# A change to a kernel

A Trainium2 kernel in Tile for eight cores. Each change is traced through the code before it is run; then its result is given, and at the end why.

## The inputs

From the reference program:

~~~python
kernel_name = 'mk_flamingo_gated_d1_seqx_r8_4a3276'
~~~

The reference program's inputs, by name, type and shape, before any split over the cores:

~~~text
x: bfloat16 [8, 128, 256]
ctx_2048: bfloat16 [8, 128, 256]
g_xattn: bfloat16 [1]
g_ffn: bfloat16 [1]
L0_xattn_wq: bfloat16 [256, 256]
L0_xattn_bq: bfloat16 [256]
L0_xattn_wkv: bfloat16 [512, 256]
L0_xattn_bkv: bfloat16 [512]
L0_xattn_wp: bfloat16 [256, 256]
L0_xattn_bp: bfloat16 [256]
L0_ffn_gate_weight: bfloat16 [64, 256]
L0_ffn_Wg: bfloat16 [64, 176, 256]
L0_ffn_Wu: bfloat16 [64, 176, 256]
L0_ffn_Wd: bfloat16 [64, 256, 176]
L0_ffn_Sg: bfloat16 [352, 256]
L0_ffn_Su: bfloat16 [352, 256]
L0_ffn_Sd: bfloat16 [256, 352]
~~~

## The kernel

This version passes the check below.

~~~python
import concourse.bass as bass
from concourse import mybir
ACT = mybir.ActivationFunctionType
ALU = mybir.AluOpType
AX = mybir.AxisListType
F32 = mybir.dt.float32
BF = mybir.dt.bfloat16
MAGIC = 12582912.0
NQ, QW = 4, 64
GROUPS = [list(range(8))]
ALL = ("core_a", "core_b", "hbm")
def input_shard_spec():
    return {
        "x": (ALL, None, None),
        "ctx_2048": (ALL, None, None),
        "L0_ffn_Wg": (ALL, None, None),
        "L0_ffn_Wu": (ALL, None, None),
        "L0_ffn_Wd": (ALL, None, None),
    }
def kernel(tc, ins, outs):
    from contextlib import ExitStack
    with ExitStack() as es:
        _body(es, tc, ins, outs)
def _body(es, tc, ins, outs):
    nc = tc.nc
    V, S, G, T = nc.vector, nc.scalar, nc.gpsimd, nc.tensor
    cp = es.enter_context(tc.tile_pool(name="cp", bufs=1))
    wk = es.enter_context(tc.tile_pool(name="wk", bufs=3))
    pA = es.enter_context(tc.tile_pool(name="pA", bufs=4, space=bass.MemoryType.PSUM))
    pB = es.enter_context(tc.tile_pool(name="pB", bufs=2, space=bass.MemoryType.PSUM))
    pC = es.enter_context(tc.tile_pool(name="pC", bufs=2, space=bass.MemoryType.PSUM))
    ET = mybir.EngineType
    es.enter_context(tc.manual_schedule(engines={ET.PE, ET.Activation, ET.DVE, ET.Pool}))
    def bank(pool, dt=F32):
        return pool.tile([128, 512 if dt == F32 else 1024], dt, tag="bank", name="bank")
    def sb(shape, dt, name):
        return cp.tile(shape, dt, name=name)
    def flat(ap):
        return ap.rearrange("p a b -> p (a b)")
    xall = sb([128, 8, 256], BF, "xall")
    gall = sb([128, 8, 8], BF, "gall")
    yr = [sb([128, 8, QW], BF, f"yr{q}") for q in range(NQ)]
    fall = [sb([128, 8, QW], BF, f"fall{q}") for q in range(NQ)]
    shared = [xall[:], gall[:]] + [t[:] for t in yr + fall]
    def exchange(out, in_, acquire=None, **kw):
        sem = next(slots)
        inc = cc.remote_dma_broadcast_einops(out, in_, remote_sem=sem, **kw)
        cc.wait_inc(sem, inc, acquire=[out if acquire is None else acquire])
    ALLGATHER = dict(repeat="R p f -> S p R f")
    ALLTOALL = dict(rearrange="R p S f -> S p R f")
    x_sb = sb([128, 256], BF, "x_sb")
    nc.sync.dma_start(x_sb[:], ins["x"][0])
    ctx_sb = sb([128, 256], BF, "ctx_sb")
    wq_sb = sb([128, 2, 256], BF, "wq_sb")
    nc.scalar.dma_start(wq_sb[:], ins["L0_xattn_wq"].rearrange("(t p) h -> p t h", p=128))
    nc.sync.dma_start(ctx_sb[:], ins["ctx_2048"][0])
    wkv_sb = sb([128, 4, 256], BF, "wkv_sb")
    wkv_r = ins["L0_xattn_wkv"].rearrange("(t p) h -> p t h", p=128)
    nc.scalar.dma_start(wkv_sb[:, 0:2], wkv_r[:, 0:2])
    nc.sync.dma_start(wkv_sb[:, 2:4], wkv_r[:, 2:4])
    S.preload_act_table_set("natural_log_exp_and_others")
    bkv_b = sb([128, 512], BF, "bkv_b")
    nc.sync.dma_start(bkv_b[:], ins["L0_xattn_bkv"][:].unsqueeze(0).broadcast_to([128, 512]))
    wp_sb = sb([128, 2, 256], BF, "wp_sb")
    nc.sync.dma_start(wp_sb[:], ins["L0_xattn_wp"].rearrange("(t p) h -> p t h", p=128))
    bp_b = sb([128, 256], BF, "bp_b")
    nc.sync.dma_start(bp_b[:], ins["L0_xattn_bp"][:].unsqueeze(0).broadcast_to([128, 256]))
    gate_sb = sb([64, 256], BF, "gate_sb")
    nc.sync.dma_start(gate_sb[:], ins["L0_ffn_gate_weight"][:, :])
    gg = sb([128, 2], BF, "gg")
    nc.sync.dma_start(gg[:, 0:1], ins["g_xattn"][:].unsqueeze(0).broadcast_to([128, 1]))
    nc.sync.dma_start(gg[:, 1:2], ins["g_ffn"][:].unsqueeze(0).broadcast_to([128, 1]))
    bpT = sb([128, 2], BF, "bpT")
    nc.sync.dma_start(bpT[:], ins["L0_xattn_bp"].rearrange("(t p) -> p t", p=128))
    sg_sb = sb([88, 4, 256], BF, "sg_sb")
    su_sb = sb([88, 4, 256], BF, "su_sb")
    sd_sb = sb([128, 2, 352], BF, "sd_sb")
    nc.sync.dma_start(sg_sb[:], ins["L0_ffn_Sg"].rearrange("(t p) h -> p t h", p=88))
    nc.sync.dma_start(su_sb[:], ins["L0_ffn_Su"].rearrange("(t p) h -> p t h", p=88))
    nc.sync.dma_start(sd_sb[:], ins["L0_ffn_Sd"].rearrange("(t p) m -> p t m", p=128))
    wT = {n: sb([128, 2, 1408], BF, "wT" + n) for n in "gu"}
    wdT = [sb([128, 1, 2048], BF, f"wdT{b}") for b in range(2)]
    for n in "gu":
        nc.sync.dma_start_transpose(out=wT[n][:], in_=ins["L0_ffn_W" + n].rearrange("e m h -> (e m) h"))
    wd_r = ins["L0_ffn_Wd"].rearrange("e h m -> (e h) m")
    for b in range(2):
        nc.sync.dma_start_transpose(out=wdT[b][:], in_=wd_r[:, 48 * b : 48 * b + 128])
    ident = sb([128, 128], BF, "ident")
    tri0 = sb([128, 128], BF, "tri0")
    tri = sb([128, 128], BF, "tri")
    G.memset(ident[:], 1.0)
    G.affine_select(out=ident[:], in_=ident[:], compare_op=ALU.is_equal, fill=0.0, base=0,
                    pattern=[[-1, 128]], channel_multiplier=1)
    bq_sb = sb([128, 2], BF, "bq_sb")
    nc.gpsimd.dma_start(bq_sb[:], ins["L0_xattn_bq"].rearrange("(t p) -> p t", p=128))
    iota = sb([128, 96], BF, "iota")
    identf = sb([128, 128], F32, "identf")
    hbuf = [sb([128, 2, 128], BF, f"hbuf{i}") for i in range(3)]
    def pool_constants():
        G.tensor_copy(identf[:], ident[:])
        G.iota(iota[:], pattern=[[1, 96]], base=1, channel_multiplier=0, allow_small_or_imprecise_dtypes=True)
        G.memset(tri0[:], 1.0)
        G.affine_select(out=tri0[:], in_=tri0[:], compare_op=ALU.is_gt, fill=0.0, base=0,
                        pattern=[[1, 128]], channel_multiplier=-1)
        G.tensor_scalar(tri[:], ident[:], -1024.0, None, ALU.mult)
        G.tensor_tensor(tri[:], tri[:], tri0[:], ALU.add)
        for t in hbuf:
            G.memset(t[:], 0.0)
    ones = sb([128, 128], BF, "ones")
    V.memset(ones[:], 1.0)
    avg = sb([128, 128], BF, "avg")
    V.memset(avg[:], 1.0 / 128.0)
    hm = sb([128, 2], F32, "hm")
    V.memset(hm[:, 0:1], 0.0)
    V.memset(hm[:, 1:2], 1.0)
    for g in range(4):
        V.memset(hm[32 * g : 32 * g + 16, 0:1], 1.0)
        V.memset(hm[32 * g : 32 * g + 16, 1:2], 0.0)
    msk = sb([128, 9, 8], BF, "msk")
    V.memset(msk[:, 8], 0.0)
    off = sb([128, 9, 8], BF, "off")
    V.memset(off[:], 1024.0)
    V.memset(off[0:1], 1152.0)
    V.memset(off[:, 8], 0.0)
    eps = sb([128, 1], F32, "eps")
    V.memset(eps[:], 1e-5)
    mg = sb([128, 2], F32, "mg")
    V.memset(mg[:, 0:1], MAGIC)
    V.memset(mg[:, 1:2], -MAGIC)
    vaug = sb([128, 16, 17], BF, "vaug")
    V.memset(vaug[:], 1.0)
    def layer_norm_stats(src, tag):
        st = sb([128, 6], F32, "st" + tag)
        V.bn_stats(st[:], src)
        mv = sb([128, 2], F32, "mv" + tag)
        V.bn_aggr(mv[:], st[:])
        rstd = sb([128, 1], F32, "rstd" + tag)
        S.activation(rstd[:], mv[:, 1:2], ACT.Ln, bias=eps[:])
        S.activation(rstd[:], rstd[:], ACT.Exp, scale=-0.5)
        return mv, rstd
    def w_amax(w, name):
        a = sb([128, 2], F32, name + "_amax")
        V.tensor_reduce(a[:], w[:], AX.X, ALU.max, apply_absolute_value=True)
        return a
    def w_scales(a, name):
        s = sb([128, 2], F32, name + "_s")
        V.tensor_scalar(s[:], a[:], 1.0 / 127.0, 1e-8, ALU.mult, ALU.max)
        inv = sb([128, 2], F32, name + "_inv")
        V.reciprocal(inv[:], s[:])
        return s, inv
    def evac(dst, src, eng):
        if eng is S:
            S.activation(dst, src, ACT.Copy)
        else:
            V.tensor_copy(dst, src)
    def warm(n, w=512, ps=None):
        ps = bank(pA) if ps is None else ps
        for _ in range(n):
            T.matmul(ps[:, 0:w], lhsT=ones[:], rhs=ones[:].unsqueeze(1).broadcast_to([128, w // 128, 128]), start=True, stop=True)
    def transposes(ps, blocks):
        for o, src in blocks:
            p, w = src.shape
            T.transpose(ps[0:w, o : o + p], src, ident[0:p, 0:p])
    warm(6)
    mv, rstd = layer_norm_stats(x_sb[:], "a")
    psct = bank(pC, BF)
    for k in range(2):
        T.transpose(psct[:, k * 128 : (k + 1) * 128], ctx_sb[:, k * 128 : (k + 1) * 128], ident[:])
    pswk = bank(pB, BF)
    transposes(pswk, [((k * 2 + c) * 128, wkv_sb[:, c, k * 128 : (k + 1) * 128]) for k in range(2) for c in range(2)])
    pswv = bank(pB, BF)
    transposes(pswv, [((k * 2 + c) * 128, wkv_sb[:, 2 + c, k * 128 : (k + 1) * 128]) for k in range(2) for c in range(2)])
    warm(2, 256)
    s_wq, inv_wq = w_scales(w_amax(wq_sb, "wq"), "wq")
    xc = sb([128, 256], F32, "xc")
    V.tensor_scalar(xc[:], x_sb[:], mv[:, 0:1], rstd[:], ALU.subtract, ALU.mult)
    wq_t = sb([128, 2, 256], F32, "wq_t")
    wqi = sb([128, 2, 256], BF, "wqi")
    ctxT = sb([128, 2, 128], BF, "ctxT")
    wkT = sb([128, 2, 256], BF, "wkT")
    S.activation(wq_t[:, 0], wq_sb[:, 0], ACT.Identity, scale=inv_wq[:, 0:1], bias=mg[:, 0:1])
    G.tensor_scalar(wq_t[:, 1], wq_sb[:, 1], inv_wq[:, 1:2], MAGIC, ALU.mult, ALU.add)
    S.activation(flat(ctxT[:]), psct[:, 0:256], ACT.Copy)
    S.activation(wqi[:, 0], wq_t[:, 0], ACT.Identity, bias=mg[:, 1:2])
    G.tensor_scalar(wqi[:, 1], wq_t[:, 1], MAGIC, 1.0, ALU.subtract, ALU.mult)
    S.activation(flat(wkT[:]), pswk[:, 0:512], ACT.Copy)
    pool_constants()
    amax = sb([128, 1], F32, "amax1")
    V.tensor_reduce(amax[:], xc[:], AX.X, ALU.max, apply_absolute_value=True)
    s_wq4 = sb([128, 2], F32, "s_wq4")
    V.tensor_scalar(s_wq4[:], s_wq[:], 0.25, None, ALU.mult)
    s1 = sb([128, 1], F32, "s1")
    V.tensor_scalar(s1[:], amax[:], 1.0 / 127.0, 1e-8, ALU.mult, ALU.max)
    inv1 = sb([128, 1], F32, "inv1")
    V.reciprocal(inv1[:], s1[:])
    xt = sb([128, 256], F32, "xt")
    V.tensor_scalar(xt[:], xc[:], inv1[:], MAGIC, ALU.mult, ALU.add)
    bq4 = sb([128, 2], F32, "bq4")
    V.tensor_scalar(bq4[:], bq_sb[:], 0.25, None, ALU.mult)
    xdq = sb([128, 256], BF, "xdq")
    V.tensor_scalar(xdq[:], xt[:], MAGIC, s1[:], ALU.subtract, ALU.mult)
    pswq = bank(pC, BF)
    for c in range(2):
        transposes(pswq, [((k * 2 + c) * 128, wqi[:, c, k * 128 : (k + 1) * 128]) for k in range(2)])
    psk = [bank(pA), bank(pA)]
    def keys(i):
        for c in range(2):
            for k in range(2):
                T.matmul(psk[i][:, c * 128 : (c + 1) * 128], lhsT=wkT[:, k, c * 128 : (c + 1) * 128], rhs=ctxT[:, k, :],
                         start=(k == 0), stop=False)
            T.matmul(psk[i][:, c * 128 : (c + 1) * 128], lhsT=bkv_b[:, c * 128 : (c + 1) * 128], rhs=avg[:],
                     start=False, stop=True)
    wqT = sb([128, 2, 256], BF, "wqT")
    S.activation(flat(wqT[:]), pswq[:, 0:512], ACT.Copy)
    keys(0)
    psxd = bank(pB, BF)
    for k in range(2):
        T.transpose(psxd[:, k * 128 : (k + 1) * 128], xdq[:, k * 128 : (k + 1) * 128], ident[:])
    keys(1)
    k2 = sb([128, 2, 2, 128], BF, "k2")
    psk_v = [t[:, 0:256].rearrange("p (c f) -> p c f", c=2) for t in psk]
    xdqT = sb([128, 2, 128], BF, "xdqT")
    V.tensor_copy(flat(xdqT[:]), psxd[:, 0:256])
    S.activation(k2[:, :, 1], psk_v[1], ACT.Copy, scale=hm[:, 1:2])
    V.tensor_scalar(k2[:, :, 0], psk_v[0], hm[:, 0:1], None, ALU.mult)
    psq = [bank(pA), bank(pA)]
    for c in range(2):
        for k in range(2):
            T.matmul(psq[c][:, 0:128], lhsT=wqT[:, k, c * 128 : (c + 1) * 128], rhs=xdqT[:, k, :], start=(k == 0), stop=(k == 1))
    qT = [sb([128, 128], BF, f"qT{c}") for c in range(2)]
    V.tensor_scalar(qT[0][:], psq[0][:, 0:128], s_wq4[:, 0:1], bq4[:, 0:1], ALU.mult, ALU.add)
    S.activation(qT[1][:], psq[1][:, 0:128], ACT.Identity, scale=s_wq4[:, 1:2], bias=bq4[:, 1:2])
    wvT = sb([128, 2, 256], BF, "wvT")
    S.activation(flat(wvT[:]), pswv[:, 0:512], ACT.Copy)
    warm(4, 256)
    wp_amax = w_amax(wp_sb, "wp")
    pss = [None] * 4
    pst = [None] * 4
    negmax = sb([128, 4, 4], BF, "negmax")
    pT = sb([128, 4, 4, 128], BF, "pT")
    tg = sb([128, 2], F32, "tg")
    for g in range(4):
        pss[g] = bank(pA)
        for c in range(2):
            sl = slice(32 * g, 32 * g + 32)
            T.matmul(pss[g][:, c * 256 : (c + 1) * 256], lhsT=qT[c][sl, :], rhs=k2[sl, c].rearrange("p r f -> p (r f)"),
                     start=True, stop=True)
    psv = bank(pB)
    def scores_t(g, pool):
        pst[g] = bank(pool)
        sl = slice(32 * g, 32 * g + 32)
        for i in range(4):
            c, r = i // 2, i % 2
            T.matmul(pst[g][:, i * 128 : (i + 1) * 128], lhsT=k2[sl, c, r, :], rhs=qT[c][sl, :], start=(i == 0), stop=False)
    scores_t(0, pC)
    scores_t(1, pC)
    scores_t(2, pB)
    def rowmax(g, eng=V):
        eng.tensor_reduce(negmax[:, g], pss[g][:, :].rearrange("p (a b) -> p a b", b=128), AX.X, ALU.max, negate=True)
    def exps(g):
        for i in range(4):
            T.matmul(pst[g][:, i * 128 : (i + 1) * 128], lhsT=negmax[:, g, i : i + 1].broadcast_to([128, 128]), rhs=ident[:],
                     start=False, stop=(i == 3))
        S.activation(pT[:, g].rearrange("p a b -> p (a b)"), pst[g][:, :], ACT.Exp)
    def pv(pso, g):
        for i in range(4):
            h = 8 * (i // 2) + 2 * g + i % 2
            T.matmul(pso[:, h * 17 : (h + 1) * 17], lhsT=pT[:, g, i, :], rhs=vaug[:, h, :], start=True, stop=True)
    s_wp = sb([128, 2], F32, "s_wp")
    inv_wp = sb([128, 2], F32, "inv_wp")
    wp_t = sb([128, 2, 256], F32, "wp_t")
    wpi = sb([128, 2, 256], F32, "wpi")
    gsum = sb([64, 1], F32, "gsum")
    gc = sb([64, 256], F32, "gc")
    S.activation(gc[:], gate_sb[:], ACT.Copy, scale=1.0 / 256.0, accum_out=gsum[:])
    S.activation(gc[:], gate_sb[:], ACT.Identity, scale=-1.0, bias=gsum[:])
    G.tensor_scalar(s_wp[:], wp_amax[:], 1.0 / 127.0, 1e-8, ALU.mult, ALU.max)
    for k in range(2):
        T.matmul(psv[:, 0:256], lhsT=ctxT[:, k, :], rhs=wvT[:, k, :], start=(k == 0), stop=False)
    T.matmul(psv[:, 0:256], lhsT=ident[:], rhs=bkv_b[:, 256:512], start=False, stop=True)
    S.activation(vaug[:, :, 0:16], psv[:, 0:256].rearrange("p (h d) -> p h d", d=16), ACT.Copy)
    rowmax(0)
    exps(0)
    rowmax(1)
    V.reciprocal(inv_wp[:], s_wp[:])
    for c in range(2):
        G.tensor_scalar(wp_t[:, c], wp_sb[:, c], inv_wp[:, c : c + 1], MAGIC, ALU.mult, ALU.add)
    cc = es.enter_context(tc.collective(replica_groups=GROUPS, shared_outs=shared, sems=2 + 2 * NQ))
    slots = iter(cc.sems)
    exps(1)
    scores_t(3, pA)
    rowmax(2)
    exps(2)
    psg = bank(pB)
    for k in range(2):
        T.transpose(psg[:, k * 64 : (k + 1) * 64], gc[:, k * 128 : (k + 1) * 128], identf[0:64, 0:64])
    rowmax(3)
    exps(3)
    psoA = bank(pA)
    pv(psoA, 0)
    pv(psoA, 1)
    pv(psoA, 2)
    for c in range(2):
        V.tensor_scalar(wpi[:, c], wp_t[:, c], MAGIC, s_wp[:, c : c + 1], ALU.subtract, ALU.mult)
    S.activation(tg[:], gg[:], ACT.Exp, scale=2.0)
    gateT = sb([128, 2, 64], F32, "gateT")
    S.activation(flat(gateT[:]), psg[:, 0:128], ACT.Copy, scale=-1.0)
    gate2 = sb([128, 2, 2, 64], BF, "gate2")
    S.activation(gate2[:, :, 0], gateT[:], ACT.Copy)
    pswp = bank(pC)
    def wp_transpose(c):
        for k in range(2):
            T.transpose(pswp[:, (k * 2 + c) * 128 : (k * 2 + c + 1) * 128], wpi[:, c, k * 128 : (k + 1) * 128], identf[:])
    wp_transpose(0)
    psoB = bank(pA)
    pv(psoB, 3)
    wp_transpose(1)
    wpT = sb([128, 2, 256], BF, "wpT")
    S.activation(flat(wpT[:]), pswp[:, :], ACT.Copy)
    psw2 = bank(pC)
    for k in range(2):
        for t in range(2):
            T.matmul(psw2[:, k * 64 : (k + 1) * 64], lhsT=wpi[:, t, k * 128 : (k + 1) * 128], rhs=gateT[:, t],
                     start=(t == 0), stop=(t == 1))
    w2 = sb([128, 2, 2, 64], BF, "w2")
    psw2_v = psw2[:, 0:128].rearrange("p (k e) -> p k e", k=2)
    S.activation(w2[:, :, 0], psw2_v, ACT.Copy)
    psxt = bank(pB, BF)
    for k in range(2):
        T.transpose(psxt[:, k * 128 : (k + 1) * 128], x_sb[:, k * 128 : (k + 1) * 128], ident[:])
    xT = sb([128, 2, 128], BF, "xT")
    S.activation(flat(xT[:]), psxt[:, 0:256], ACT.Copy)
    wbank = bank(pA)
    psxg = bank(pB)
    warm(1, 512, wbank)
    rs = sb([128, 2, 8], F32, "rs")
    o_sb = sb([128, 2, 8, 16], F32, "o_sb")
    so = sb([128, 2], F32, "so")
    def recip(pso, q0, q1):
        o_v = pso[:, 0:272].rearrange("p (c q d) -> p c q d", c=2, d=17)
        V.reciprocal(rs[:, :, q0:q1].unsqueeze(3), o_v[:, :, q0:q1, 16:17])
    def normalise(pso, q0, q1):
        o_v = pso[:, 0:272].rearrange("p (c q d) -> p c q d", c=2, d=17)
        V.tensor_tensor(o_sb[:, :, q0:q1], o_v[:, :, q0:q1, 0:16],
                        rs[:, :, q0:q1].unsqueeze(3).broadcast_to([128, 2, q1 - q0, 16]), ALU.mult)
    def absmax(q0, q1, i):
        V.tensor_reduce(so[:, i : i + 1], o_sb[:, :, q0:q1], AX.XYZ, ALU.max, apply_absolute_value=True)
    recip(psoA, 0, 6)
    V.tensor_tensor(gate2[:, :, 1], gateT[:], gate2[:, :, 0], ALU.subtract)
    normalise(psoA, 0, 6)
    V.tensor_scalar(tg[:], tg[:], 1.0, None, ALU.add)
    recip(psoB, 6, 8)
    absmax(0, 6, 0)
    normalise(psoB, 6, 8)
    V.tensor_scalar(so[:, 0:1], so[:, 0:1], 1e-8 * 127.0, None, ALU.max)
    absmax(6, 8, 1)
    V.reciprocal(tg[:], tg[:])
    V.tensor_scalar(so[:, 0:1], so[:, 0:1], so[:, 1:2], 1.0 / 127.0, ALU.max, ALU.mult)
    V.tensor_scalar(tg[:], tg[:], -2.0, 1.0, ALU.mult, ALU.add)
    invo = sb([128, 1], F32, "invo")
    V.reciprocal(invo[:], so[:, 0:1])
    sotg = sb([128, 1], F32, "sotg")
    V.tensor_tensor(sotg[:], so[:, 0:1], tg[:, 0:1], ALU.mult)
    ot = sb([128, 256], F32, "ot")
    V.tensor_scalar(ot[:], o_sb[:].rearrange("p c q d -> p (c q d)"), invo[:], MAGIC, ALU.mult, ALU.add)
    for n, src in enumerate((xT[:, 0], xT[:, 1], bpT[:, 0:1].broadcast_to([128, 128]), bpT[:, 1:2].broadcast_to([128, 128]))):
        for i in range(2):
            T.matmul(psxg[:, n // 2 * 64 : n // 2 * 64 + 64], lhsT=src, rhs=gate2[:, n % 2, i],
                     start=(n % 2 == 0 and i == 0), stop=(n % 2 == 1 and i == 1))
    swT = {n: sb([128, 2, 352], BF, "swT" + n) for n in "gu"}
    sdT = sb([88, 4, 256], BF, "sdT")
    def prep_s(n, w):
        ps = bank(pB, BF)
        transposes(ps, [(k * 352 + t * 88, w[:, t, k * 128 : (k + 1) * 128]) for k in range(2) for t in range(4)])
        evac(flat(swT[n][:]), ps[:, 0:704], S)
    prep_s("g", sg_sb)
    warm(2, 512, wbank)
    psot = bank(pC)
    for k in range(2):
        T.transpose(psot[:, k * 128 : (k + 1) * 128], ot[:, k * 128 : (k + 1) * 128], identf[:])
    odqT = sb([128, 2, 128], BF, "odqT")
    V.tensor_tensor(w2[:, :, 1], psw2_v, w2[:, :, 0], ALU.subtract)
    xb = sb([128, 256], F32, "xb")
    V.scalar_tensor_tensor(out=xb[:], in0=bp_b[:], scalar=tg[:, 0:1], in1=x_sb[:], op0=ALU.mult, op1=ALU.add)
    V.tensor_scalar(flat(odqT[:]), psot[:, 0:256], MAGIC, None, ALU.subtract)
    xga = sb([128, 64], F32, "xga")
    V.tensor_copy(xga[:], psxg[:, 0:64])
    xg = sb([128, 64], F32, "xg")
    V.scalar_tensor_tensor(out=xg[:], in0=psxg[:, 64:128], scalar=tg[:, 0:1], in1=xga[:], op0=ALU.mult, op1=ALU.add)
    prep_s("u", su_sb)
    psx = bank(pA)
    for k in range(2):
        T.matmul(psx[:, 0:256], lhsT=odqT[:, k, :], rhs=wpT[:, k, :], start=(k == 0), stop=(k == 1))
    psl = bank(pA)
    for k in range(2):
        for i in range(2):
            T.matmul(psl[:, 0:64], lhsT=odqT[:, k, :], rhs=w2[:, k, i], start=(k == 0 and i == 0), stop=(k == 1 and i == 1))
    warm(6, 512, wbank)
    x1 = sb([128, 256], F32, "x1")
    V.scalar_tensor_tensor(out=x1[:], in0=psx[:, 0:256], scalar=sotg[:], in1=xb[:], op0=ALU.mult, op1=ALU.add)
    lgs = sb([128, 64], F32, "lgs")
    V.scalar_tensor_tensor(out=lgs[:], in0=psl[:, 0:64], scalar=sotg[:], in1=xg[:], op0=ALU.mult, op1=ALU.add)
    st2 = sb([128, 6], F32, "st2")
    V.bn_stats(st2[:], x1[:])
    lg = lgs[:].rearrange("p (a b) -> p a b", b=8)
    gm = sb([128, 8], F32, "gm")
    V.tensor_reduce(gm[:], lg, AX.X, ALU.max)
    mv2 = sb([128, 2], F32, "mv2")
    V.bn_aggr(mv2[:], st2[:])
    rstd2 = sb([128, 1], F32, "rstd2")
    S.activation(rstd2[:], mv2[:, 1:2], ACT.Ln, bias=eps[:])
    S.activation(rstd2[:], rstd2[:], ACT.Exp, scale=-0.5)
    g8 = sb([128, 8], F32, "g8")
    V.max(g8[:], gm[:])
    pen = sb([128, 8], F32, "pen")
    V.tensor_scalar(pen[:], gm[:], g8[:, 2:3], -1e30, ALU.is_lt, ALU.mult)
    tmp = sb([128, 8, 8], F32, "tmp")
    V.tensor_tensor(tmp[:], lg, pen[:].unsqueeze(2).broadcast_to([128, 8, 8]), ALU.add)
    nmx = sb([128, 1], F32, "nmx")
    V.tensor_scalar(nmx[:], g8[:, 0:1], rstd2[:], -1.0, ALU.mult, ALU.mult)
    E = sb([128, 64], F32, "E")
    esum = sb([128, 1], F32, "esum")
    S.activation(E[:], lgs[:], ACT.Exp, scale=rstd2[:], bias=nmx[:], accum_out=esum[:])
    S.preload_act_table_set("silu_and_others")
    t8 = sb([128, 8], F32, "t8")
    V.max(t8[:], flat(tmp[:]))
    xnb = sb([128, 256], BF, "xnb")
    V.tensor_scalar(xnb[:], x1[:], mv2[:, 0:1], rstd2[:], ALU.subtract, ALU.mult)
    V.tensor_scalar(E[:], E[:], 1e-30, None, ALU.max)
    gw = sb([128, 8, 8], BF, "gw")
    V.scalar_tensor_tensor(out=flat(gw[:]), in0=flat(tmp[:]), scalar=t8[:, 5:6], in1=E[:], op0=ALU.is_ge, op1=ALU.mult)
    exchange(gall[:], gw[:], **ALLTOALL)
    exchange(xall[:], xnb[:], **ALLGATHER)
    G.affine_select(out=wdT[0][:, 0, :], in_=wdT[0][:, 0, :], compare_op=ALU.is_gt, fill=0.0, base=48,
                    pattern=[[0, 2048]], channel_multiplier=-1)
    psxn = bank(pC, BF)
    for k in range(2):
        T.transpose(psxn[:, k * 128 : (k + 1) * 128], xnb[:, k * 128 : (k + 1) * 128], ident[:])
    xnTb = sb([128, 2, 128], BF, "xnTb")
    V.tensor_copy(flat(xnTb[:]), psxn[:, 0:256])
    tgr = sb([128, 1], F32, "tgr")
    V.reciprocal(tgr[:], esum[:])
    V.tensor_tensor(tgr[:], tgr[:], tg[:, 1:2], ALU.mult)
    warm(1, 512, wbank)
    psg = bank(pB)
    psu = bank(pB)
    def shared_up(ps, n, t):
        for k in range(2):
            T.matmul(ps[0:88, t * 128 : (t + 1) * 128], lhsT=swT[n][:, k, t * 88 : (t + 1) * 88], rhs=xnTb[:, k, :],
                     start=(k == 0), stop=(k == 1))
    for t in range(4):
        shared_up(psg, "g", t)
    for t in range(2):
        shared_up(psu, "u", t)
    hs_g = sb([88, 512], BF, "hs_g")
    S.activation(hs_g[:], psg[0:88, :], ACT.Silu)
    hs = sb([88, 4, 128], BF, "hs")
    wb = sb([128, 2, 4, 8, 2], BF, "wb")
    wv = gall[:].rearrange("p j (h e) -> p h e j", h=2)
    V.tensor_scalar(flat(msk[:, 0:8]), flat(gall[:]), 0.0, None, ALU.is_gt)
    psp = bank(pC)
    T.matmul(psp[:, 0:72], lhsT=avg[:], rhs=flat(off[:]), start=True, stop=False)
    T.matmul(psp[:, 0:72], lhsT=tri[:], rhs=flat(msk[:]), start=False, stop=False)
    for i in range(8):
        n = 8 - i
        T.matmul(psp[:, (i + 1) * 8 : 72].rearrange("p (a b) -> p a b", b=8), lhsT=ones[:],
                 rhs=msk[:, i, :].unsqueeze(1).broadcast_to([128, n, 8]), start=False, stop=(i == 7))
    psp_v = psp[:, 0:64].rearrange("p (j h e) -> p h e j", h=2, e=4)
    for t in range(2, 4):
        shared_up(psu, "u", t)
    psd = bank(pA, BF)
    transposes(psd, [(t * 256 + c * 128, sd_sb[:, c, t * 88 : (t + 1) * 88]) for t in range(4) for c in range(2)])
    evac(flat(sdT[:]), psd[0:88, 0:1024], S)
    lb = sb([128, 2, 4, 8, 2], BF, "lb")
    nn = sb([128, 2, 4, 8], F32, "nn")
    cm = sb([128, 8], F32, "cm")
    def labels(hf):
        V.tensor_copy(lb[:, hf], psp_v[:, hf].unsqueeze(3).broadcast_to([128, 4, 8, 2]))
    sel = sb([128, 2, 3, 8, 128], BF, "sel")
    selw = sb([128, 2, 3, 8, 128], BF, "selw")
    def px(ap):
        return ap.rearrange("p j (s two) -> p j s two", two=2)
    def row(a, b):
        return iota[:, a:b].rearrange("p (s two) -> p s two", two=2).unsqueeze(1).broadcast_to([128, 8, (b - a) // 2, 2])
    def dup(t, hf, e, n):
        return t[:, hf, e].unsqueeze(2).broadcast_to([128, 8, n, 2])
    def last(hf, t, e, col):
        V.tensor_tensor(sel[:, hf, t, :, col], nn[:, hf, e], cm[:, hf * 4 + e : hf * 4 + e + 1].broadcast_to([128, 8]), ALU.is_equal)
    def build(hf, t):
        V.tensor_tensor(px(sel[:, hf, t, :, 0:96]), row(0, 96), dup(lb, hf, t, 48), ALU.is_equal)
        V.tensor_tensor(px(sel[:, hf, t, :, 96:128]), row(32 * t, 32 * t + 32), dup(lb, hf, 3, 16), ALU.is_equal)
        last(hf, t, t, 95)
        if t == 2:
            last(hf, 2, 3, 127)
    def weigh(hf, t):
        V.tensor_tensor(px(selw[:, hf, t, :, 0:96]), px(sel[:, hf, t, :, 0:96]), dup(wb, hf, t, 48), ALU.mult)
        V.tensor_tensor(px(selw[:, hf, t, :, 96:128]), px(sel[:, hf, t, :, 96:128]), dup(wb, hf, 3, 16), ALU.mult)
        V.scalar_tensor_tensor(out=selw[:, hf, t, :, 95], in0=nn[:, hf, t], scalar=96.0, in1=wb[:, hf, t, :, 0],
                               op0=ALU.is_ge, op1=ALU.mult)
        if t == 2:
            V.scalar_tensor_tensor(out=selw[:, hf, 2, :, 127], in0=nn[:, hf, 3], scalar=96.0, in1=wb[:, hf, 3, :, 0],
                                   op0=ALU.is_ge, op1=ALU.mult)
    xgT = sb([128, 2, 2, 3, 128], BF, "xgT")
    pgs = {}
    def gather(hf, t, eng):
        if t == 0:
            pgs[hf] = [bank(pA), bank(pA)]
        for k in range(2):
            for j in range(8):
                T.matmul(pgs[hf][k][:, t * 128 : (t + 1) * 128], lhsT=xall[:, j, k * 128 : (k + 1) * 128],
                         rhs=sel[:, hf, t, j, :], start=(j == 0), stop=(j == 7))
            evac(xgT[:, hf, k, t], pgs[hf][k][:, t * 128 : (t + 1) * 128], eng)
    selT = sb([128, 2, 3, 1024], BF, "selT")
    def sel_transpose(hf, t, eng):
        ps = bank(pB, BF)
        for j in range(8):
            T.transpose(ps[:, j * 128 : (j + 1) * 128], selw[:, hf, t, j, :], ident[:])
        evac(selT[:, hf, t, :], ps[:, :], eng)
    oe = sb([128, 2, 3, 256], BF, "oe")
    psh, hh, hgs = {}, {}, {}
    def up(e):
        hf, e4 = e // 4, e % 4
        psh[e] = bank(pC)
        for i, n in ((0, "g"), (2, "u")):
            for m in range(2):
                for k in range(2):
                    o = e * 176 + m * 48
                    rhs = xgT[:, hf, k, e4, 0:96] if e4 < 3 else xgT[:, hf, k, :, 96:128]
                    dst = psh[e][:, (i + m) * 96 : (i + m + 1) * 96]
                    T.matmul(dst if e4 < 3 else dst.rearrange("p (a b) -> p a b", b=32), lhsT=wT[n][:, k, o : o + 128], rhs=rhs,
                             start=(k == 0), stop=(k == 1))
        hg = wk.tile([128, 192], BF, name="hg", tag="hg")
        S.activation(hg[:], psh[e][:, 0:192], ACT.Silu)
        hgs[e] = hg
    def hidden(e):
        hh[e] = hbuf[e % 3]
        V.tensor_tensor(hh[e][:, :, 0:96], psh[e][:, 192:384].rearrange("p (m s) -> p m s", m=2),
                        hgs[e][:].rearrange("p (m s) -> p m s", m=2), ALU.mult)
    def down(e):
        hf, e4 = e // 4, e % 4
        pse = bank(pA)
        for m in range(2):
            T.matmul(pse[:, 0:256], lhsT=hh[e][:, m, :], rhs=wdT[m][:, 0, e * 256 : (e + 1) * 256], start=(m == 0), stop=(m == 1))
        if e4 < 3:
            S.activation(oe[0:96, hf, e4, :], pse[0:96, 0:256], ACT.Copy)
        else:
            for t in range(3):
                evac(oe[96:128, hf, t, :], pse[32 * t : 32 * t + 32, 0:256], S)
    labels(0)
    V.tensor_scalar(cm[:], psp[:, 64:72], 96.0, None, ALU.max)
    V.tensor_copy(nn[:], psp_v)
    build(0, 0)
    gather(0, 0, S)
    build(0, 1)
    gather(0, 1, S)
    build(0, 2)
    up(0)
    gather(0, 2, S)
    labels(1)
    build(1, 0)
    build(1, 1)
    hidden(0)
    up(1)
    gather(1, 0, S)
    build(1, 2)
    down(0)
    hidden(1)
    V.tensor_copy(wb[:].rearrange("p h e j two -> p (h e) j two")[:, 0:4], wv[:, 0].unsqueeze(3).broadcast_to([128, 4, 8, 2]))
    V.tensor_copy(wb[:].rearrange("p h e j two -> p (h e) j two")[:, 4:8], wv[:, 1].unsqueeze(3).broadcast_to([128, 4, 8, 2]))
    weigh(0, 0)
    up(2)
    gather(1, 1, S)
    down(1)
    hidden(2)
    up(3)
    weigh(0, 1)
    gather(1, 2, S)
    down(2)
    hidden(3)
    V.tensor_tensor(flat(hs[:]), psu[0:88, :], hs_g[:], ALU.mult)
    weigh(0, 2)
    up(4)
    sel_transpose(0, 0, S)
    down(3)
    hidden(4)
    up(5)
    weigh(1, 0)
    sel_transpose(0, 1, V)
    down(4)
    hidden(5)
    up(6)
    weigh(1, 1)
    sel_transpose(0, 2, S)
    down(5)
    hidden(6)
    up(7)
    weigh(1, 2)
    sel_transpose(1, 0, V)
    down(6)
    hidden(7)
    yp = sb([128, NQ, 8, QW], BF, "yp")
    psy = {}
    def combine(q, hf):
        if hf == 0:
            psy[q] = [bank(pA)] * 2 if q < 3 else [bank(pA), bank(pB)]
        for t in range(3):
            for j in range(8):
                T.matmul(psy[q][j // 4][:, j * QW : (j + 1) * QW], lhsT=selT[:, hf, t, j * 128 : (j + 1) * 128],
                         rhs=oe[:, hf, t, q * QW : (q + 1) * QW], start=(hf == 0 and t == 0 and j % (8 if q < 3 else 4) == 0),
                         stop=(hf == 1 and t == 2 and j % (8 if q < 3 else 4) == (7 if q < 3 else 3)))
    def send(q):
        if q < 3:
            evac(yp[:, q].rearrange("p j f -> p (j f)"), psy[q][0][:, :], S)
        else:
            for i, eng in enumerate((V, S)):
                evac(yp[:, q, i * 4 : i * 4 + 4].rearrange("p j f -> p (j f)"), psy[q][i][:, i * 256 : (i + 1) * 256], eng)
        exchange(yr[q][:], yp[:, q], **ALLTOALL)
    fin = sb([128, 256], BF, "fin")
    def final(q):
        psf = bank(pC)
        cs = slice(q * QW, (q + 1) * QW)
        for r in range(8):
            T.matmul(psf[:, 0:QW], lhsT=ident[:], rhs=yr[q][:, r, :], start=(r == 0), stop=(r == 7))
        V.scalar_tensor_tensor(out=fin[:, cs], in0=psf[:, 0:QW], scalar=tgr[:], in1=base[:, cs], op0=ALU.mult, op1=ALU.add)
        exchange(fall[q][:], fin[:, cs], **ALLGATHER)
    def store(q):
        nc.sync.dma_start(outs[0][:, :, q * QW : (q + 1) * QW].rearrange("r p f -> p r f"), fall[q][:])
    combine(0, 0)
    sel_transpose(1, 1, S)
    combine(1, 0)
    down(7)
    sel_transpose(1, 2, V)
    pssh = bank(pC)
    for t in range(4):
        T.matmul(pssh[:, 0:256], lhsT=hs[:, t, :], rhs=sdT[:, t, :], start=(t == 0), stop=(t == 3))
    combine(2, 0)
    combine(3, 0)
    base = sb([128, 256], F32, "base")
    V.scalar_tensor_tensor(out=base[:], in0=pssh[:, 0:256], scalar=tg[:, 1:2], in1=x1[:], op0=ALU.mult, op1=ALU.add)
    for q in range(3):
        combine(q, 1)
        send(q)
    final(0)
    combine(3, 1)
    send(3)
    store(0)
    for q in range(1, 4):
        final(q)
        store(q)
~~~

## The check

Each version is built for the chip and then run in the instruction-level simulator with its race detector on. The run must end, and the outputs must be finite and agree with the reference within bounds. A version can fail by a data race, a semaphore race, a deadlock, NaN or inf, wrong values, a read of memory that it has not written, or a refusal by the build. The simulator fills memory that was never written with NaN and refuses most reads of bytes that still belong to an earlier tile. Tile gives a tile its slot at its first write; tiles of one tag take their slots in the order in which the code first writes them, while other ready work may be reordered; a deadlock over slots is found when the kernel is built.

## Change 1, to the kernel above

~~~diff
--- before.py
+++ after.py
@@ -67,11 +67,6 @@
     nc.sync.dma_start(bp_b[:], ins["L0_xattn_bp"][:].unsqueeze(0).broadcast_to([128, 256]))
     gate_sb = sb([64, 256], BF, "gate_sb")
     nc.sync.dma_start(gate_sb[:], ins["L0_ffn_gate_weight"][:, :])
-    gg = sb([128, 2], BF, "gg")
-    nc.sync.dma_start(gg[:, 0:1], ins["g_xattn"][:].unsqueeze(0).broadcast_to([128, 1]))
-    nc.sync.dma_start(gg[:, 1:2], ins["g_ffn"][:].unsqueeze(0).broadcast_to([128, 1]))
-    bpT = sb([128, 2], BF, "bpT")
-    nc.sync.dma_start(bpT[:], ins["L0_xattn_bp"].rearrange("(t p) -> p t", p=128))
     sg_sb = sb([88, 4, 256], BF, "sg_sb")
     su_sb = sb([88, 4, 256], BF, "su_sb")
     sd_sb = sb([128, 2, 352], BF, "sd_sb")
@@ -93,6 +88,11 @@
                     pattern=[[-1, 128]], channel_multiplier=1)
     bq_sb = sb([128, 2], BF, "bq_sb")
     nc.gpsimd.dma_start(bq_sb[:], ins["L0_xattn_bq"].rearrange("(t p) -> p t", p=128))
+    gg = sb([128, 2], BF, "gg")
+    nc.gpsimd.dma_start(gg[:, 0:1], ins["g_xattn"][:].unsqueeze(0).broadcast_to([128, 1]))
+    nc.gpsimd.dma_start(gg[:, 1:2], ins["g_ffn"][:].unsqueeze(0).broadcast_to([128, 1]))
+    bpT = sb([128, 2], BF, "bpT")
+    nc.gpsimd.dma_start(bpT[:], ins["L0_xattn_bp"].rearrange("(t p) -> p t", p=128))
     iota = sb([128, 96], BF, "iota")
     identf = sb([128, 128], F32, "identf")
     hbuf = [sb([128, 2, 128], BF, f"hbuf{i}") for i in range(3)]
@@ -300,11 +300,16 @@
     pv(psoA, 0)
     pv(psoA, 1)
     pv(psoA, 2)
+    psxt = bank(pB, BF)
+    for k in range(2):
+        T.transpose(psxt[:, k * 128 : (k + 1) * 128], x_sb[:, k * 128 : (k + 1) * 128], ident[:])
+    xT = sb([128, 2, 128], BF, "xT")
     for c in range(2):
         V.tensor_scalar(wpi[:, c], wp_t[:, c], MAGIC, s_wp[:, c : c + 1], ALU.subtract, ALU.mult)
     S.activation(tg[:], gg[:], ACT.Exp, scale=2.0)
     gateT = sb([128, 2, 64], F32, "gateT")
     S.activation(flat(gateT[:]), psg[:, 0:128], ACT.Copy, scale=-1.0)
+    S.activation(flat(xT[:]), psxt[:, 0:256], ACT.Copy)
     gate2 = sb([128, 2, 2, 64], BF, "gate2")
     S.activation(gate2[:, :, 0], gateT[:], ACT.Copy)
     pswp = bank(pC)
@@ -325,13 +330,15 @@
     w2 = sb([128, 2, 2, 64], BF, "w2")
     psw2_v = psw2[:, 0:128].rearrange("p (k e) -> p k e", k=2)
     S.activation(w2[:, :, 0], psw2_v, ACT.Copy)
-    psxt = bank(pB, BF)
-    for k in range(2):
-        T.transpose(psxt[:, k * 128 : (k + 1) * 128], x_sb[:, k * 128 : (k + 1) * 128], ident[:])
-    xT = sb([128, 2, 128], BF, "xT")
-    S.activation(flat(xT[:]), psxt[:, 0:256], ACT.Copy)
     wbank = bank(pA)
-    psxg = bank(pB)
+    swT = {n: sb([128, 2, 352], BF, "swT" + n) for n in "gu"}
+    sdT = sb([88, 4, 256], BF, "sdT")
+    def prep_s(n, w):
+        ps = bank(pB, BF)
+        transposes(ps, [(k * 352 + t * 88, w[:, t, k * 128 : (k + 1) * 128]) for k in range(2) for t in range(4)])
+        evac(flat(swT[n][:]), ps[:, 0:704], S)
+    prep_s("g", sg_sb)
+    prep_s("u", su_sb)
     warm(1, 512, wbank)
     rs = sb([128, 2, 8], F32, "rs")
     o_sb = sb([128, 2, 8, 16], F32, "o_sb")
@@ -346,7 +353,6 @@
     def absmax(q0, q1, i):
         V.tensor_reduce(so[:, i : i + 1], o_sb[:, :, q0:q1], AX.XYZ, ALU.max, apply_absolute_value=True)
     recip(psoA, 0, 6)
-    V.tensor_tensor(gate2[:, :, 1], gateT[:], gate2[:, :, 0], ALU.subtract)
     normalise(psoA, 0, 6)
     V.tensor_scalar(tg[:], tg[:], 1.0, None, ALU.add)
     recip(psoB, 6, 8)
@@ -363,22 +369,12 @@
     V.tensor_tensor(sotg[:], so[:, 0:1], tg[:, 0:1], ALU.mult)
     ot = sb([128, 256], F32, "ot")
     V.tensor_scalar(ot[:], o_sb[:].rearrange("p c q d -> p (c q d)"), invo[:], MAGIC, ALU.mult, ALU.add)
-    for n, src in enumerate((xT[:, 0], xT[:, 1], bpT[:, 0:1].broadcast_to([128, 128]), bpT[:, 1:2].broadcast_to([128, 128]))):
-        for i in range(2):
-            T.matmul(psxg[:, n // 2 * 64 : n // 2 * 64 + 64], lhsT=src, rhs=gate2[:, n % 2, i],
-                     start=(n % 2 == 0 and i == 0), stop=(n % 2 == 1 and i == 1))
-    swT = {n: sb([128, 2, 352], BF, "swT" + n) for n in "gu"}
-    sdT = sb([88, 4, 256], BF, "sdT")
-    def prep_s(n, w):
-        ps = bank(pB, BF)
-        transposes(ps, [(k * 352 + t * 88, w[:, t, k * 128 : (k + 1) * 128]) for k in range(2) for t in range(4)])
-        evac(flat(swT[n][:]), ps[:, 0:704], S)
-    prep_s("g", sg_sb)
-    warm(2, 512, wbank)
     psot = bank(pC)
     for k in range(2):
         T.transpose(psot[:, k * 128 : (k + 1) * 128], ot[:, k * 128 : (k + 1) * 128], identf[:])
+    psxg = bank(pB)
     odqT = sb([128, 2, 128], BF, "odqT")
+    V.tensor_tensor(gate2[:, :, 1], gateT[:], gate2[:, :, 0], ALU.subtract)
     V.tensor_tensor(w2[:, :, 1], psw2_v, w2[:, :, 0], ALU.subtract)
     xb = sb([128, 256], F32, "xb")
     V.scalar_tensor_tensor(out=xb[:], in0=bp_b[:], scalar=tg[:, 0:1], in1=x_sb[:], op0=ALU.mult, op1=ALU.add)
@@ -387,7 +383,10 @@
     V.tensor_copy(xga[:], psxg[:, 0:64])
     xg = sb([128, 64], F32, "xg")
     V.scalar_tensor_tensor(out=xg[:], in0=psxg[:, 64:128], scalar=tg[:, 0:1], in1=xga[:], op0=ALU.mult, op1=ALU.add)
-    prep_s("u", su_sb)
+    for n, src in enumerate((xT[:, 0], xT[:, 1], bpT[:, 0:1].broadcast_to([128, 128]), bpT[:, 1:2].broadcast_to([128, 128]))):
+        for i in range(2):
+            T.matmul(psxg[:, n // 2 * 64 : n // 2 * 64 + 64], lhsT=src, rhs=gate2[:, n % 2, i],
+                     start=(n % 2 == 0 and i == 0), stop=(n % 2 == 1 and i == 1))
     psx = bank(pA)
     for k in range(2):
         T.matmul(psx[:, 0:256], lhsT=odqT[:, k, :], rhs=wpT[:, k, :], start=(k == 0), stop=(k == 1))
~~~

### Trace

1. The hunks in order.
 - Hunk 1 removes the `nc.sync` loads of `gg` and `bpT`.
 - Hunk 2 adds the same loads on `nc.gpsimd`, after `bq_sb`; same shapes.
 - Hunk 3 moves the `psxt` bank (pB), its two transposes, and the `xT` evacuation to just after `pv(psoA, 2)`.
 - Hunk 4 drops the old `psxt` and the early `psxg = bank(pB)`, and puts both `prep_s` calls (two pB tiles) before `warm(1, 512, wbank)`.
 - Hunk 5 removes the `gate2[:, :, 1]` subtract from its early place.
 - Hunk 6 removes the `psxg` matmul loop and the old `prep_s("g")` and `warm(2)`. It creates `psxg = bank(pB)` after the `psot` transposes and re-adds the `gate2` subtract after the `odqT` tile.
 - Hunk 7 puts the `psxg` matmul loop after the `xga` and `xg` reads.

2. DMA moves. `bpT` is read by the `psxg` matmuls and `gg` by `S.activation(tg[:], gg[:], ACT.Exp, scale=2.0)`; both follow the loads. No cast occurs in the printed form beyond what `bq_sb` does on the same queue, and the Trainium skill's "DMA: Bandwidth & Descriptors" permits plain and casting DMAs from GpSimd. Each `[128, 1]` piece has its own destination column. Closed.

3. `psxt` early: does pB, with bufs=2, have a slot? Order of pB tiles: pswk, pswv, psxd, psv, pst[2], psg (gate), psxt, prep g, prep u, psxg, then the later `psg`. psxt takes the slot of pst[2], whose last reader is the Exp of `exps(2)`, issued before it. On PE the transposes of psxt come after `pv(psoA, 2)`, which reads that Exp's output. No cycle. ACT then runs tg, gateT, xT; xT needs psxt, which does not need ACT later than `exps(2)`. Closed.

4. prep g needs the gate `psg` slot, freed by the gateT Copy; prep u needs psxt, freed by the xT Copy. Both are earlier on ACT. `sg_sb` and `su_sb` are loaded by sync DMAs far above. `ident[0:p, 0:p]` with p = 88 and output rows 0:128, columns up to 352 + 3·88 + 88 = 704 of 1024. Fits.

5. pA around there: psoA, psoB, wbank, then psx, psl. That sequence is unchanged by the diff. pC: pswp, psw2, psot, psxn; also unchanged. Is `swT`/`sdT` renamed? No; defined earlier, used later. Fine.

6. `psxg` now. Program order after the change on DVE:
 - the `gate2[:, :, 1]` subtract, the `w2[:, :, 1]` subtract, `xb`, `odqT`,
 - `V.tensor_copy(xga[:], psxg[:, 0:64])`,
 - the `xg` scalar_tensor_tensor reading `psxg[:, 64:128]`.

 The diff's context places these lines before the re-added loop `for n, src in enumerate((xT[:, 0], ...` that issues `T.matmul(psxg[...])`. Are there any earlier writes to `psxg`? Between `psxg = bank(pB)` and `xga` the lines are `odqT`, two subtracts, `xb`, and the odqT evacuation; none touch psxg. The loop from the earlier place was removed in the same hunk.

7. So the first access to the psxg tile is a read. Tile derives dependencies from the trace order: a matmul traced after a read becomes a write-after-read, and the read waits on no producer. The read thus obtains bytes not produced by any write to that tile.

8. What form does it take? Tile gives a slot at the first write. Read before any write means the tile has no slot or holds an earlier tile's data. psxg would take the slot of prep g, following the rotation. Those bytes held bf16 transposes of `sg_sb`, so even with a slot the bytes belong to an earlier tile, and the simulator refuses that read. Could the scheduler hoist the matmuls ahead of the reads? The WAR edge holds them behind. Could it be a deadlock, with the read waiting for a slot that only a later write gives? The matmul sits behind the read by WAR, so a build-time cycle or refusal is conceivable, but a read of an unwritten tile is the underlying fact.

9. The rest. `gate2[:, :, 1]` is written before its matmul readers: traced earlier, so ordered. `psl` and `psx` need odqT, wpT and w2, all before. Removing `warm(2, 512, wbank)` leaves `wbank` written by `warm(1)` and `warm(6)`. The later `psg`, `psu` on pB take slots of prep u and psxg; freed by the prep u Copy and `xg`. Closed.

10. Weighing: the DVE reads of `psxg` by `xga` and `xg` precede its only writes, on every schedule. Nothing else found fails earlier. The forecast is a read of memory that was never written or still holds another tile's data, with a build-side deadlock or refusal as the lesser alternative.

Verdict before the run: it reads memory that it has not written, or goes out of bounds (chance of passing: 2 in 100).

### Result

The version failed with a data race.

~~~text
concourse.bass_interp.WorkerRaceCondition: Worker process crashed during simulation: 1 (exit code 1), 2 (exit code 1), 3 (exit code 1), 4 (exit code 1), 5 (exit code 1), 6 (exit code 1), 7 (exit code 1), 8 (exit code 1)
Worker 1 raised bass_rust.PsumBankConflict: PSUM bank conflict (core 0): DVE READ(bank_491) and the earlier Activation READ(bank_447) both use PSUM bank 5, partitions 0-31, and nothing orders them: the earlier instruction is Activation instruction #26 and engine DVE is only synchronized with Activation instructions through #25. Two engines may not access one 2048-byte PSUM bank within the same 32-partition quadrant at the same time, reads included and whether or not their bytes overlap (here partitions 0-127 on Activation and 0-127 on DVE): the bank is one single-ported RAM per partition and t [cut]
Prior Instruction I-456 : ACT Activation wait:S[PE_88]>=123 out=[dt.bfloat16@swTg_444_set:[[704, 128], [1, 704]]] in=[dt.bfloat16@bank_447_set:[[1024, 128], [1, 704]], 0, 1, 0] func=ActivationFunctionType.Copy  update:S[Activation_88]++1 layer=timed_kernel
Current Instruction I-499 : DVE TensorCopy out=[dt.float32@xga_498_set:[[64, 128], [1, 64]]] in=[dt.float32@bank_491_set:[[512, 128], [1, 64]]]  update:S[DVE_88]+=5 layer=timed_kernel
Prior Instruction Traceback:
File "kernel.py", line 23, in kernel
_body(es, tc, ins, outs)
File "kernel.py", line 340, in _body
prep_s("g", sg_sb)
File "kernel.py", line 339, in prep_s
evac(flat(swT[n][:]), ps[:, 0:704], S)
~~~

## Trying a fix

Steps 6 to 8 found it. DVE's current instruction I-499 is `xga` reading bank_491, `psxg`, before any matmul writes it. The prior instruction, Activation I-456, still reads bank_447, the tile of `prep_s("g", sg_sb)`, in the same PSUM bank 5; no matmul stands between to order them.

~~~diff
--- before.py
+++ after.py
@@ -380,12 +380,12 @@
     V.scalar_tensor_tensor(out=xb[:], in0=bp_b[:], scalar=tg[:, 0:1], in1=x_sb[:], op0=ALU.mult, op1=ALU.add)
     V.tensor_scalar(flat(odqT[:]), psot[:, 0:256], MAGIC, None, ALU.subtract)
+    for n, src in enumerate((xT[:, 0], xT[:, 1], bpT[:, 0:1].broadcast_to([128, 128]), bpT[:, 1:2].broadcast_to([128, 128]))):
+        for i in range(2):
+            T.matmul(psxg[:, n // 2 * 64 : n // 2 * 64 + 64], lhsT=src, rhs=gate2[:, n % 2, i],
+                     start=(n % 2 == 0 and i == 0), stop=(n % 2 == 1 and i == 1))
     xga = sb([128, 64], F32, "xga")
     V.tensor_copy(xga[:], psxg[:, 0:64])
     xg = sb([128, 64], F32, "xg")
     V.scalar_tensor_tensor(out=xg[:], in0=psxg[:, 64:128], scalar=tg[:, 0:1], in1=xga[:], op0=ALU.mult, op1=ALU.add)
-    for n, src in enumerate((xT[:, 0], xT[:, 1], bpT[:, 0:1].broadcast_to([128, 128]), bpT[:, 1:2].broadcast_to([128, 128]))):
-        for i in range(2):
-            T.matmul(psxg[:, n // 2 * 64 : n // 2 * 64 + 64], lhsT=src, rhs=gate2[:, n % 2, i],
-                     start=(n % 2 == 0 and i == 0), stop=(n % 2 == 1 and i == 1))
     psx = bank(pA)
     for k in range(2):
~~~

The matmuls now write `psxg` before `xga` and `xg` read it, and their first write waits for the `prep_s("g", sg_sb)` evacuation. They follow the `gate2[:, :, 1]` subtract and the `psot` transposes, so no cycle of PE and DVE arises. The order of first writes in pB stays prep g, prep u, `psxg`. A hidden second fault in the moved loads or the early `psxt` is the remaining small risk. Chance of passing: 94 in 100.

The patched version passed the check.

The pass confirms the order of write and reads and shows no second fault; the patched version was not run on a chip. The patch cures the fault and gives up no part of the change: on PE the loop stays between the `psot` transposes and `psx`. In the cause, "still reads" goes too far: the message says only that nothing orders the two reads. No hunk was tested alone, and no other place needs mending.

## Why change 1 failed

The deciding rule is in the message and in the Trainium skill's PSUM page: two engines may not access one bank and quadrant together, reads included. Before the change the loop stood ahead of `xga`: its first matmul waited for the slot's last reader, and `xga` waited for the matmuls. A chip would be harmed: even without an overlap, `xga` and `xg` take bytes that are not the gate product, and these enter `lgs` (not run).

The trace in hindsight. Steps 6 and 7 found the misplaced loop, and step 8 correctly named prep g as the earlier owner of the slot. Step 8 went wrong at "the simulator refuses that read": it assumed that the stale-bytes check is met first, and never asked what orders DVE against prep g's reader on another engine.

The printed code answers that. `evac(flat(swT[n][:]), ps[:, 0:704], S)` reads the bank on Activation after the `w2[:, :, 0]` Copy. The DVE lines before `xga` need `gateT`, `gate2`, `w2` and `psot`, none of which depends on that evacuation, so an unordered pair in one bank was visible. The build-side deadlock held open in steps 8 and 10 did not occur: the program was built and simulated.

Step 3 listed `psv` before `pst[2]`, but `scores_t(2, pB)` is written first; its conclusion stands. Step 9 has `psxg` freed by `xg`, which holds for the patched version; in the failing one its last accesses are the misplaced matmuls, which are also ahead of `psu` on PE. The slots of prep g, prep u and `psxg` and the 704 columns recount correctly, and the patched version's pass bears out that nothing else in the change fails the check.

To carry over. When a move leaves a PSUM tile read before its first write, find the previous tile in that slot and check whether the early reader is ordered after that tile's last access on another engine; the bank conflict can be reported before the stale data.
